# A change to a kernel

A Trainium2 kernel in raw Bass. Each change is traced through the code before it is run; then its result is given, and at the end why.

## The inputs

From the reference program:

~~~python
kernel_name = 'mk_gnn_resnorm_d4_gnn_r32_20a787'
~~~

The reference program's inputs, by name, type and shape:

~~~text
x: float32 [6250, 64]
src: int32 [100000]
dst: int32 [100000]
edge_attr_32: float32 [100000, 32]
edge_type_2: int32 [100000]
L0_gnn_relation_emb: float32 [2, 64]
L0_gnn_att_w: float32 [128, 1]
L0_gnn_att_b: float32 [1]
L0_gnn_W_w: float32 [64, 64]
L0_gnn_W_b: float32 [64]
L1_gnn_W_std: float32 [64, 64]
L1_gnn_a_src_std: float32 [64]
L1_gnn_a_dst_std: float32 [64]
L1_gnn_b_std: float32 [64]
L1_gnn_W_skip: float32 [128, 64]
L1_gnn_a_src_skip: float32 [64]
L1_gnn_a_dst_skip: float32 [64]
L1_gnn_b_skip: float32 [64]
L2_gnn_Wq: float32 [64, 64]
L2_gnn_bq: float32 [64]
L2_gnn_Wk: float32 [64, 64]
L2_gnn_bk: float32 [64]
L2_gnn_Wf: float32 [64, 64]
L2_gnn_bf: float32 [64]
L3_gnn_Wq: float32 [3, 64, 64]
L3_gnn_Wk: float32 [3, 64, 64]
L3_gnn_Wv: float32 [3, 64, 64]
L3_gnn_Wo: float32 [3, 64, 64]
L3_gnn_We: float32 [3, 32, 4]
L3_gnn_Wem: float32 [3, 160, 32]
L3_gnn_bem: float32 [3, 32]
L3_gnn_gn: float32 [3, 64]
L3_gnn_bn: float32 [3, 64]
L3_gnn_ge: float32 [3, 32]
L3_gnn_be: float32 [3, 32]
~~~

## The kernel

This version passes the check below. Parts that the changes do not touch are left out, as marked.

~~~python
from contextlib import ExitStack, contextmanager
import math
import numpy as np
import concourse.bass as bass
from concourse import mybir
F32 = mybir.dt.float32
I32 = mybir.dt.int32
BF16 = mybir.dt.bfloat16
ALU = mybir.AluOpType
ACT = mybir.ActivationFunctionType
AX = mybir.AxisListType
P = 128
N, E, D, DE, NH = 6250, 100000, 64, 32, 4
C = -(-N // P)
NP = P * C
K = 28
CHUNKS = 28
KT = K * CHUNKS
EP = P * KT
LOOPS = CHUNKS // 2
BIG = 1.0e30
REP = 4
# ... lines 23 to 74 left out
    def sbuf(self, name, shape, dtype=F32):
        return self.ctx.enter_context(scratch(self.nc, name, shape, dtype))
# ... lines 77 to 99 left out
def edge_rows(dram):
    return dram[0:EP, :].rearrange("(p k) w -> p k w", p=P)
def edge_rows_after(dram, n):
    return dram[n:EP + n, :].rearrange("(p k) w -> p k w", p=P)
# ... lines 104 to 119 left out
def start(nc, g, a):
    with phase(nc) as ph:
# ... lines 122 to 126 left out
        banks = ph.psum("banks", [P, 8, 512])[:]
        ph.now = ph.block(drained=False)
        ready = prepare(nc, g, a, ph, banks, work, halves, later["b_rows"])
        layer0_edges(nc, g, a, ph, banks, later, ready)
def prepare(nc, g, a, ph, banks, tiles, halves, b_rows):
# ... lines 132 to 150 left out
    sums = ph.sbuf("sums", [P, 4, C])
# ... lines 152 to 159 left out
    ps_hist, ps_cum, ps_tot, ps_w = (banks[:, i] for i in range(2, 6))
# ... lines 161 to 164 left out
    def _(sp):
        sp.dma_start(dst_i, a["dst_ext"]).then_inc(s["dst_loaded"], 16)
        sp.dma_start(src_i, a["src_pad"]).then_inc(s["loaded"], 16)
        sp.dma_start(typ_i, a["type_pad"]).then_inc(s["loaded"], 16)
        sp.dma_start(g.x[:], node_rows(a["x_pad"])).then_inc(s["loaded"], 16)
        sp.dma_start(gat_wT[:], a["gat_wT"]).then_inc(s["loaded"], 16)
        sp.dma_start(gat_a[:], a["gat_a"]).then_inc(s["loaded"], 16)
        sp.dma_start(g.gat_w[:, 0, 0:D], a["gat_w_skip"]).then_inc(s["loaded"], 16)
        sp.dma_start(g.gat_w[0:D, 1, 0:D], a["gat_w_std"]).then_inc(s["loaded"], 16)
        sp.wait_ge(s["dst_loaded"], 16)
        sp.wait_ge(s["loaded"], 16 * LOADS)
# ... lines 176 to 179 left out
    def _(act):
# ... lines 181 to 188 left out
        act.dma_start(g.d_b1[0:EP, :].rearrange("(p k) w -> p (k w)", p=P), zeros[:, 0:KT]).then_inc(s["zeroed"], 16)
        n = 1
        for d in (g.d_b1, g.d_b64, g.d_b96):
            act.dma_start(d[EP:EP + 2 * K, :], zeros[0:2 * K, 0:d.shape[1]]).then_inc(s["zeroed"], 16)
            n += 1
        for d in (g.d_e66, g.d_e72):
            w = d.shape[1]
            act.dma_start(d[EP + 1:, :], zeros[:, 0:w]).then_inc(s["zeroed"], 16)
            act.dma_start(d[EP:EP + 1, 0:w], empty[0:1, 72 - w:72]).then_inc(s["zeroed"], 16)
# ... lines 198 to 214 left out
    def _(v):
# ... lines 216 to 231 left out
        with v.Fori(0, LOOPS) as t:
            for b in range(2):
                cols = bass.ds((2 * t + b) * K, K)
# ... lines 235 to 249 left out
        nc.vector.tensor_copy(sums[:, 0], count[:]).then_inc(s["ready"], 1)
# ... lines 251 to 262 left out
        nc.vector.tensor_copy(g.idx_first[:], sums[:, 3]).then_inc(s["firsts_ready"], 1)
# ... lines 264 to 272 left out
        v.wait_ge(s["loaded"], 16 * LOADS)
# ... lines 274 to 310 left out
    def _(pe):
        for b in range(2):
            pe.sem_inc(s["onehot_used"][b], 1)
        pe.wait_ge(s["dve_link"], 1)
        nc.tensor.matmul(ps_hist[:, 0:C], zero_hot[:], zero_hot[:, 0:C], start=True, stop=False)
        with pe.Fori(0, LOOPS) as t:
            for b in range(2):
                pe.wait_ge(s["onehot_ready"][b], t + 1)
                for k in range(K):
                    mm = nc.tensor.matmul(ps_hist[:, 0:C], lo_hot[:, b, :, k], hi_hot[:, b, :, k],
                                          start=False, stop=False)
                mm.then_inc(s["onehot_used"][b], 1)
# ... lines 323 to 326 left out
        nc.tensor.matmul(ps_tot[:, 0:C], g.ones[:], sums[:, 0], start=True, stop=True).then_inc(s["pe_done"], 1)
        pe.wait_ge(s["keys_set"], 1)
        nc.tensor.transpose(ps_turn, flat(set_row[:]), g.ident[:]).then_inc(s["keys_turned"], 1)
        pe.wait_ge(s["loaded"], 16 * LOADS)
# ... lines 331 to 337 left out
def layer0_edges(nc, g, a, ph, banks, tiles, ready):
# ... lines 339 to 341 left out
    SG_BANKS = len(SG)
# ... lines 343 to 346 left out
    b_rows, pairs, earlier, sums = (tiles[n] for n in "b_rows pairs earlier sums".split())
# ... lines 348 to 359 left out
    prime = ph.sbuf("prime", [1, 2 * REP])
    ps_key, ps_sum, ps_same = (banks[:, 0], banks[:, 1]), banks[:, 2:2 + SG_BANKS], (banks[:, 6], banks[:, 7])
# ... lines 362 to 366 left out
    def _(sp):
        sp.dma_start(relw[:], a["rel_rows"].partition_broadcast(P)).then_inc(s["loaded"], 16)
        sp.dma_start(att_b[:], a["att_b"].partition_broadcast(P)).then_inc(s["loaded"], 16)
        sp.wait_ge(s["x_spread"], 16 * C)
        with sp.Fori(0, LOOPS) as t:
            for b in range(2):
                cols = bass.ds((2 * t + b) * K, K)
                sp.wait_ge(s["b_turned"], 2 * t + b + 1)
                sp.dma_start(b_rows[:, 1 - b], edge_rows_after(g.d_b64, K)[:, cols, :]).then_inc(s["b_loaded"][1 - b], 16)
    @block.vector
    def _(v):
        nc.vector.memset(ps_same[0][:, 0:MASK_ROWS * K], 0.0)
        nc.vector.memset(mask_rows(ps_same[1])[:, :, 0:1], 0.0).then_inc(s["zeros_set"], 1)
# ... lines 380 to 382 left out
        v.wait_ge(s["loaded"], 32)
# ... lines 384 to 394 left out
        v.sem_inc(s["seed_taken"], 1)
        with v.Fori(0, LOOPS) as t:
            for b in range(2):
                chunk = 2 * t + b
                link = Link(v, s["dve_link"], chunk * LINKS)
                cols = bass.ds(chunk * K, K)
                v.wait_ge(s["pairs_used"][b], t + 1)
                nc.vector.tensor_copy(key_f[:, b], g.key[:, cols]).then_inc(s["keys_f"], 1)
# ... lines 403 to 432 left out
                nc.vector.tensor_copy(idx[:, b], idx_f[:]).then_inc(s["idx_ready"][b], 1)
                assert link.n == LINKS, link.n
    @block.tensor
    def _(pe):
        for b in range(2):
            pe.sem_inc(s["pairs_used"][b], 1)
        with pe.Fori(0, LOOPS) as t:
            for b in range(2):
                chunk = 2 * t + b
                pe.wait_ge(s["keys_f"], chunk + 1)
                for i, (k0, k1) in enumerate(KG):
                    if i >= 2:
                        pe.wait_ge(s["pairs_ready"], len(KG) * chunk + i - 1)
                    for k in range(k0, k1):
                        mm = nc.tensor.matmul(ps_key[i % 2][:, (k - k0) * P:(k - k0 + 1) * P],
                                              key_f[:, b, k:k + 1].to_broadcast([P, P]), g.ident[:],
                                              start=True, stop=True)
                    mm.then_inc(s["keys_turned"], 1)
# ... lines 451 to 453 left out
                for i, (k0, k1) in enumerate(SG):
                    for k in range(k0, k1):
                        mm = nc.tensor.matmul(ps_sum[:, i, (k - k0) * D:(k - k0 + 1) * D],
                                              pairs[:, b, k, :], b_f[:, b, :, k], start=True, stop=True)
                mm.then_inc(s["pairs_used"][b], 1)
    @block.scalar
    def _(act):
        act.sem_inc(s["sums_copied"], 1)
        act.sem_inc(s["b_turned"], 1)
        def turn_b(chunk, b, loads):
            nc.scalar.copy(mask_rows(ps_same[b])[:, :, 1:], mid(g.same[:, bass.ds(chunk * K + 1, K - 1)], MASK_ROWS))
            act.wait_ge(s["b_loaded"][b], 16 * loads)
            nc.scalar.copy(b_f[:, b], b_rows[:, b].rearrange("p k f -> p f k")).then_inc(s["b_turned"], 1)
# ... lines 467 to 470 left out
        nc.scalar.copy(b_f[:, 0], b_rows[:, 0].rearrange("p k f -> p f k")).then_inc(s["b_turned"], 1)
        with act.Fori(0, LOOPS) as t:
            for b in range(2):
# ... lines 474 to 479 left out
                for i, (k0, k1) in enumerate(SG):
                    cp = nc.scalar.copy(flat(sums[:, b, k0:k1, :]), ps_sum[:, i, 0:(k1 - k0) * D])
                cp.then_inc(s["sums_copied"], 1)
    @block.gpsimd
    def _(gp):
        for b in range(2):
            for r in range(REP):
                gp.dma_start(prime[0:1, REP * b + r:REP * b + r + 1], g.d_x[0:1, 0:1]).then_inc(added[b][r], 16)
        gp.wait_ge(ready["b_zeroed"], 16)
        gp.wait_ge(ready["firsts_ready"], 1)
        gp.wait_ge(ready["loaded"], 16 * 7)
# ... lines 491 to 494 left out
        with gp.Fori(0, LOOPS) as t:
            for b in range(2):
                chunk = 2 * t + b
                gp.wait_ge(s["idx_ready"][b], t + 1)
                gp.wait_ge(s["sums_copied"], chunk + 2)
                for k in range(K):
# ... lines 501 to 505 left out
                    gp.sem_inc(s["pool_steps"], 1)
                    gp.indirect_dma_start(g.d_acc[r][:, :], offset(idx[:, b, k:k + 1]), sums[:, b, k, :], None,
                                          compute_op=ALU.add).then_inc(added[b][r], 16)
        for r in range(REP):
            for b in range(2):
                gp.wait_ge(added[b][r], 16 * (PER * LOOPS + 1))
        gp.wait_ge(s["x_spread"], 16 * C)
NG = 7
GC = C // NG
# ... lines 515 to 518 left out
STEPS = AHEAD + CHUNKS
# ... lines 520 to 522 left out
def edge_tiles(kind, update=False, clear=None, **_):
    X = COLS.get(kind, 0)
    H = NH if kind == "multi" else 1
    R = D + 2 * H
    TW = {"gat": D + 2, "dot": 2 * D, "multi": 2 * D + DE if update else 2 * D}[kind]
    BW = {"gat": 1, "dot": D, "multi": D + DE if update else D}[kind]
    EW = DE if kind == "multi" else 1
    tiles = dict(b_rows=[P, K, BW], b_f=[P, 2, BW, K], values=[P, 2, R, K], state=[P, 2, K, R],
# ... lines 531 to 536 stand in the diff
def widen_maxima(nc, out, maxima, width, heads):
    nc.vector.tensor_copy(out[:, 0:width].rearrange("p (h d) -> p h d", h=heads), bc(maxima, width // heads))
    return nc.vector.tensor_copy(out[:, width:width + heads], maxima)
def edges(nc, g, ph, banks, rows, tiles, ready, kind, a=None, update=False, clear=None):
    H = NH if kind == "multi" else 1
    FZ = D + H
    R = FZ + H
    table = {"gat": g.d_t66, "dot": g.d_t128, "multi": g.d_t160 if update else g.d_t128}[kind]
# ... lines 545 to 547 left out
    spread = {"gat": g.d_b1, "dot": g.d_b64, "multi": g.d_b96 if update else g.d_b64}[kind]
    BW = spread.shape[1]
    seed0 = D + 1 if kind == "gat" else 0
    states = g.d_e72 if kind == "multi" else g.d_e66
    multi = kind == "multi"
# ... lines 553 to 559 stand in the diff
    HF = D // H
    if multi:
        FR = HF // 2
        SCANS = [(h * HF + f, h * HF + f + FR, h * FR) for h in range(H) for f in range(0, HF, FR)]
    else:
        FR = FZ // 2 + 1
        SCANS = [(0, FR, 0), (FR, FZ, 0)]
    FA = SCANS[len(SCANS) // 2 - 1][1]
    LINES = [(k, k + K // 4) for k in range(0, K, K // 4)]
# ... lines 569 to 579 stand in the diff
    idx = ph.sbuf("idx", [P, 2, K], I32)
    given = ph.sbuf("given", [P, FZ])
    maxima = ph.sbuf("maxima", [P, H, K + 1])
    logits = ph.sbuf("logits", [P, H, K])
# ... lines 584 to 593 stand in the diff
    if X:
        member = ph.sbuf("member", [P, X, SET])
        hot, keys, found = tiles["hot"], tiles["keys"], tiles["found"]
# ... lines 597 to 609 stand in the diff
    block = ph.now
    def pairs(eng, body):
        with eng.Fori(0, LOOPS - 1 if X else LOOPS) as t:
            for b in range(2):
                body(t, b, True)
        if X:
            for b in range(2):
                body(LOOPS - 1, b, False)
    def step_keys(n):
        return g.d_key[bass.ds((n - 1) * X * P, X * P)].partition_broadcast(P)
# ... lines 620 to 628 stand in the diff
                sp.wait_ge(s["hot_made"], X * (n - 2))
            sp.dma_start(keys[:, n % 2], step_keys(n)).then_inc(s["keys_loaded"][n % 2], 16)
        if clear is not None:
            sp.wait_ge(s["zeros_set"], 1)
        sp.wait_ge(ready["spread_done"], 16 * C)
        for c in range(2):
            if c:
                sp.wait_ge(s["b_turned"], c)
            sp.dma_start(b_rows[:], edge_rows(spread)[:, c * K:c * K + K, :]).then_inc(s["b_loaded"], 16)
        def one(t, b, more):
            chunk = 2 * t + b
            cols = bass.ds(chunk * K, K)
            if multi:
                if update:
                    sp.wait_ge(s["e_stored"][b], 16 * (t + 1))
                sp.sem_inc(s["sp_steps"], 1)
# ... lines 645 to 650 stand in the diff
                sp.dma_start(keys[:, b], step_keys(chunk + AHEAD + 4)).then_inc(s["keys_loaded"][b], 16)
            if clear is not None:
                sp.dma_start(edge_rows(clear)[:, cols, :], zeros[:]).then_inc(s["e_stored"][b], 16)
            if kind == "dot":
# ... lines 655 to 666 stand in the diff
            gp.wait_ge(s["rows_used"][b], t + 1)
            gp.wait_ge(s["idx_ready"][b], t + 1)
            gp.sem_inc(s["pool_steps"], 1)
            for k in range(columns):
                gp.indirect_dma_start(rows[:, b, k, :], None, table[:, :],
                                      offset(idx[:, b, k:k + 1])).then_inc(s["gathered"][b], 16)
# ... lines 673 to 675 left out
        with gp.Fori(1 if X else 0, LOOPS) as t:
# ... lines 677 to 680 left out
        gp.wait_ge(s["gathered"][0], 16 * (KG * LOOPS - X * AHEAD))
        gp.wait_ge(s["gathered"][1], 16 * KG * LOOPS)
    @block.scalar
    def _(act):
        def turn_e(n):
            for half, (q0, q1) in enumerate(HALVES):
                act.wait_ge(s["e_turned"], 2 * n + half + 1)
# ... lines 688 to 693 stand in the diff
        for b in range(2):
# ... lines 695 to 706 stand in the diff
            chunk = 2 * t + b
            cols = bass.ds(chunk * K, K)
            if not update:
                act.wait_ge(s["spread_done"], (PARTS + 1) * (chunk + 1))
                widen_mask((chunk + 1) * K)
            if multi and not update:
                turn_e(chunk)
            if update:
                act.wait_ge(s["pre_ready"], chunk + 1)
                nc.scalar.activation(norm, norm, ACT.Gelu_apprx_tanh).then_inc(s["gelu_done"], 1)
                act.wait_ge(s["centred"], chunk + 1)
# ... lines 718 to 729 stand in the diff
                nc.scalar.activation(keep_z[:, :, 1:], factors[:, 0, :, 1:], ACT.Exp)
            nc.scalar.activation(first_f[:], factors[:, 0, :, 0], ACT.Exp).then_inc(s["exps_done"], 1)
# ... lines 732 to 739 stand in the diff
            act.wait_ge(s["states_half"], chunk + 1)
            nc.scalar.copy(state[:, b, :, 0:FA], values[:, b, 0:FA, :].rearrange("p f k -> p k f"))
            act.wait_ge(s["states_done"], chunk + 1)
            nc.scalar.copy(state[:, b, :, FA:], values[:, b, FA:, :].rearrange("p f k -> p k f")).then_inc(s["states_turned"], 1)
            act.wait_ge(s["states_turned"], chunk + 3)
            act.dma_start(edge_rows(states)[:, cols, :], state[:, b]).then_inc(s["stored"][b], 16)
        pairs(act, one)
        act.wait_ge(s["tails_shifted"], 1)
        nc.scalar.activation(flat(fac[:]), flat(fac[:]), ACT.Exp).then_inc(s["tails_exp"], 1)
        for b in range(2):
# ... lines 750 to 755 stand in the diff
            for i in range(X):
                if not first:
                    pe.wait_ge(s["cols_taken"], X * (n - 2) + i + 1)
                pe.wait_ge(s["hot_made"], X * (n - 1) + i + 1)
                for j in range(SETS):
                    mm = nc.tensor.matmul(ps_cols[i], hot[:, place, i, j, :],
                                          flat(g.proj[:, j * SET:(j + 1) * SET, :]),
                                          start=j == 0, stop=j == SETS - 1)
                mm.then_inc(s["cols_done"], 1)
        if X:
# ... lines 766 to 769 left out
            with pe.Fori(0, LOOPS - 1) as t:
                for b in range(2):
                    columns(2 * t + b + AHEAD + 3, 1 - b)
        def join_tails():
            pe.wait_ge(s["tails_wide"], 1)
            nc.tensor.transpose(ps_t[0:FZ, 0:P], g.tail[:, 0:FZ], g.ident[:])
            nc.tensor.transpose(ps_t[0:FZ, P:2 * P], wide[:], g.ident[:]).then_inc(s["tails_turned"], 1)
            pe.wait_ge(s["tails_joined"], 1)
            nc.tensor.transpose(ps_b[:, 0:FZ], sm[:, 0:P], g.ident[0:FZ, 0:FZ])
            nc.tensor.transpose(ps_b[:, FZ:2 * FZ], mx[:, 0:P], g.ident[0:FZ, 0:FZ]).then_inc(s["tails_given"], 1)
# ... lines 780 to 786 stand in the diff
                    pe.wait_ge(s["e_copied"], 2 * n + 1)
                for q in range(q0, q1):
# ... lines 789 to 837 stand in the diff
    def _(v):
        def one_hots(place, loads):
            v.wait_ge(s["keys_loaded"][place], 16 * loads)
# ... lines 841 to 851 left out
        for b in range(2):
            nc.vector.tensor_copy(idx[:, b], g.src[:, b * K:b * K + K]).then_inc(s["idx_ready"][b], 1)
        for b in range(2):
            v.sem_inc(s["rows_used"][b], 1)
        if X:
# ... lines 857 to 862 left out
            for n in range(AHEAD):
                pick(n + 1, rows[:, 0, KG - X * (AHEAD - n):K - X * (AHEAD - n), :], link)
# ... lines 865 to 872 left out
        if multi:
            nc.vector.memset(keep_z[:, :, 0:1], 0.0)
        nc.vector.memset(same_w[:, :, 0:1], 0.0).then_inc(s["state_init"], 1)
# ... lines 876 to 884 stand in the diff
                first = b_f[:, b, :, 0]
                nc.vector.scalar_tensor_tensor(first, before, g.same[:, bass.ds(start, 1)], first,
                                               ALU.mult, ALU.add).then_inc(s["spread_done"], 1)
# ... lines 888 to 890 left out
            mask = ps_same[:, 0:PW * K]
# ... lines 892 to 894 left out
        if X:
            pick(AHEAD + 1, rows[:, 0, KG:K, :], link)
            one_hots((AHEAD + 3) % 2, (AHEAD + 4) // 2)
        def one(t, b, more):
            chunk = 2 * t + b
            link = Link(v, s["dve_link"], chunk * LINKS)
            G, B, V = rows[:, b], b_f[:, b].rearrange("p f k -> p k f"), values[:, b]
# ... lines 902 to 905 left out
            v.wait_ge(s["gathered"][b], 16 * (KG * (t + 1) - (X * AHEAD if b == 0 else 0)))
            nc.vector.tensor_copy(idx[:, b], g.src[:, bass.ds((chunk + 2) * K, K)]).then_inc(s["idx_ready"][b], 1)
            if update:
                e = e_rows[:, b]
# ... lines 910 to 915 stand in the diff
                                               ALU.mult, ALU.add).then_inc(s["centred"], 1)
                spread_next(2)
                v.wait_ge(s["squared"], chunk + 1)
                link(nc.vector.tensor_reduce(stat[:, 1], sq[:], AX.X, ALU.add))
                nc.vector.tensor_scalar(stat[:, 1], stat[:, 1], 1.0 / DE, 1e-5, ALU.mult, ALU.add).then_inc(s["var_ready"], 1)
                v.wait_ge(s["centred"], chunk + 1)
                link(nc.vector.tensor_tensor(norm, norm, mid(gs[:, 0], K), ALU.mult))
                v.wait_ge(s["rooted"], chunk + 1)
                link(nc.vector.reciprocal(stat[:, 1], stat[:, 1]))
                link(nc.vector.tensor_tensor(norm, norm, bc(stat[:, 1], DE), ALU.mult))
                nc.vector.tensor_tensor(e, norm, mid(gs[:, 1], K), ALU.add).then_inc(s["e_ready"][b], 1)
            if kind == "gat":
                link(nc.vector.tensor_tensor(logits[:, 0], G[:, :, D], B[:, :, 0], ALU.add))
                spread_next(0)
                link(nc.vector.scalar_tensor_tensor(logits[:, 0], logits[:, 0], 0.2, logits[:, 0], ALU.mult, ALU.max))
            else:
                for i, (q0, q1) in enumerate(LINES):
                    last = nc.vector.tensor_tensor(prod[:, q0:q1], G[:, q0:q1, k0:k0 + D], B[:, q0:q1, 0:D], ALU.mult)
                    if update and i < 3:
                        spread_next(PARTS - 3 + i)
                link(last)
                link(nc.vector.tensor_reduce(logits[:].rearrange("p h k -> p k h"),
                                             prod[:].rearrange("p k (h d) -> p k h d", h=H), AX.X, ALU.add))
                if kind == "dot":
# ... lines 940 to 949 stand in the diff
                                                    ALU.add, ALU.max)
            link(last)
            nc.vector.tensor_tensor(factors[:, 1], logits[:], maxima[:, :, 1:], ALU.subtract)
            link(nc.vector.tensor_tensor(factors[:, 0], maxima[:, :, 0:K], mid(cut_c, H), ALU.add))
            nc.vector.tensor_tensor(factors[:, 0], factors[:, 0], maxima[:, :, 1:], ALU.subtract).then_inc(s["logits_done"], 1)
            if kind != "gat" and not update:
# ... lines 956 to 963 left out
            nc.vector.tensor_tensor(V[:, 0:D, :].rearrange("p (h d) k -> p h d k", h=H),
                                    G[:, :, v0:v0 + D].rearrange("p k (h d) -> p h d k", h=H),
                                    weights.unsqueeze(2).to_broadcast([P, H, HF, K]),
                                    ALU.mult).then_inc(s["rows_used"][b], 1)
# ... lines 968 to 972 left out
            v.wait_ge(s["rows_used"][b], t + 2)
# ... lines 974 to 1008 left out
PART_BUFS = 4
TURNS = ((0, 4), (4, GC))
assert C == NG * GC and GC <= 8
def node_tiles(kind, width=D, extra=False, w_o=None, out_w=0, out=None, **_):
    R = D + 2 * (NH if kind == "multi" else 1)
    summing = kind == "sum"
    tiles = dict(agg=[P, C, D], part=[P, PART_BUFS if summing else 1, 2, REP, GC * D if summing else 1],
# ... lines 1016 to 1021 left out
def nodes(nc, g, ph, banks, turned, tiles, kind, rows=None, bias=None, gelu=False, renew=False, w_o=None, h_norm=None, copy=None,
# ... lines 1023 to 1025 left out
    H = NH if kind == "multi" else 1
    FZ = D + H
    R = FZ + H
    states = g.d_e72 if kind == "multi" else g.d_e66
    gat, multi, summing = kind == "gat", kind == "multi", kind == "sum"
# ... lines 1031 to 1034 left out
    PARTS, BUFS = 2 * REP, PART_BUFS
# ... lines 1036 to 1075 left out
    def _(sp):
        for src, dst in ((w_o, w_o_sb), (None if from_sbuf else weights, w_sb)):
            if src is not None:
                sp.dma_start(dst[:], src).then_inc(s["loaded"], 16)
        for src, dst in ((h_norm, gs), (bias, bias_sb)):
            if src is not None:
                sp.dma_start(dst[:], src.partition_broadcast(P)).then_inc(s["loaded"], 16)
        def load_sums(j):
            for ty in range(2):
                for r in range(REP):
                    sums = table_rows(g.d_acc[r][ty * NP:(ty + 1) * NP, :])[:, slice(*groups[j]), :]
                    sp.dma_start(part[:, j % BUFS, ty, r, :].rearrange("p (c f) -> p c f", f=D),
                                 sums).then_inc(s[f"collected{j}"], 16)
# ... lines 1089 to 1091 left out
        for j, (c0, c1) in enumerate(groups if store is not None else ()):
            sp.wait_ge(s["normed"], 2 * j + 2)
            sp.dma_start(node_rows(store)[:, c0:c1, :], g.x[:, c0:c1, :]).then_inc(s["stored"], 16)
        if store is not None:
            sp.wait_ge(s["stored"], 16 * NG)
# ... lines 1097 to 1104 left out
        if loads:
            sp.wait_ge(s["loaded"], 16 * len(loads))
    @block.vector
    def _(v):
# ... lines 1109 to 1127 left out
        if loads:
            v.wait_ge(s["loaded"], 16 * len(loads))
        def finish(j):
            cols = slice(*groups[j])
            v.wait_ge(s[f"collected{j}"], 16 * (PARTS if summing else GC))
            if summing:
                sums = part[:, j % BUFS]
# ... lines 1135 to 1140 left out
                nc.vector.tensor_tensor(agg[:, cols, :].rearrange("p c f -> p (c f)"), sums[:, 0, 0],
                                        sums[:, 1, 0], ALU.add).then_inc(s["summed"], 1)
# ... lines 1143 to 1168 left out
            nc.vector.tensor_tensor(fresh[:, cols, :], own[:], mid(bias_sb[:], GC), ALU.add).then_inc(s["summed"], 1)
        def normalise(j, n=0):
            cols = slice(*groups[j])
# ... lines 1172 to 1189 left out
            nc.vector.tensor_scalar(stat[:, 1], stat[:, 1], 1.0 / D, 1e-5, ALU.mult, ALU.add).then_inc(s["var_ready"], 1)
            v.wait_ge(s["rooted"], norms * j + n + 1)
# ... lines 1192 to 1213 left out
    def _(act):
# ... lines 1215 to 1217 left out
        def functions(j):
            cols = slice(*groups[j])
# ... lines 1220 to 1222 left out
            if gelu:
                act.wait_ge(s["summed"], j + 1)
                nc.scalar.activation(fresh[:, cols, :], fresh[:, cols, :], ACT.Gelu).then_inc(s["gelu_done"], 1)
            for n in range(norms if norm else 0):
                act.wait_ge(s["var_ready"], norms * j + n + 1)
                nc.scalar.activation(stat[:, 1], stat[:, 1], ACT.Sqrt).then_inc(s["rooted"], 1)
# ... lines 1229 to 1258 left out
    def _(pe):
        if loads:
            pe.wait_ge(s["loaded"], 16 * len(loads))
        if extra or summing:
            pe.wait_ge(s["ones_set"], 1)
        for p, (step, j) in enumerate(order):
# ... lines 1265 to 1267 left out
            for i, (k0, k1) in enumerate(TURNS):
                if p:
                    pe.wait_ge(s["turn_copied"], 2 * p - 1 + i)
                for k in range(k0, k1):
                    mm = nc.tensor.transpose(ps_turn[i][0:w, (k - k0) * P:(k - k0 + 1) * P],
                                             src[:, j * GC + k, :], g.ident[:])
                mm.then_inc(s["turned"], 1)
            pe.wait_ge(s["turn_copied"], 2 * p + 2)
            if step == "mix":
                if j and summing:
                    pe.wait_ge(s["activated"], j)
                elif j:
                    pe.wait_ge(s["var_ready"], norms * (j - 1) + 1)
                for k in range(GC):
                    mm = nc.tensor.matmul(ps_mix[:, k * D:(k + 1) * D], agg_T[:, j % 2, k, :], w_o_sb[:],
                                          start=True, stop=True)
                mm.then_inc(s["mixed"], 1)
            else:
                for n, (k0, k1) in enumerate(pieces):
                    if j:
                        pe.wait_ge(s["result_copied"], NB * (j - 1) + n + 1)
                    for k in range(k0, k1):
                        mm = nc.tensor.matmul(ps_out[:, n, (k - k0) * out_w:(k - k0 + 1) * out_w],
                                              rows_T[:, j % 2, k, :], weights if from_sbuf else w_sb[:],
                                              start=True, stop=True)
                    mm.then_inc(s["multiplied"], 1)
# ... lines 1294 to 1318 left out
def layer(nc, g, node, edge=None):
    with phase(nc) as ph:
        turned, rows = ph.shared("turned", *[f for f, _ in (node_tiles(**node), edge_tiles(**edge) if edge else ({}, {}))])
        wide, chunk = ph.shared("wide", *[f for _, f in (node_tiles(**node), edge_tiles(**edge) if edge else ({}, {}))])
        banks = ph.psum("banks", [P, 8, 512])[:]
        ph.now = ph.block()
# ... lines 1325 to 1329 left out
def build(nc, a, out):
    g = Graph()
    with ExitStack() as ctx:
        def sb(name, shape, dt=F32):
            return ctx.enter_context(nc.sbuf_tensor(name, shape, dt))
        def dram(name, shape, dt=F32):
            return nc.dram_tensor(name, shape, dt, kind="Internal").ap()
        g.x, g.h = sb("x", [P, C, D]), sb("h", [P, C, D])
        g.ident, g.ones, g.iota = sb("ident", [P, P]), sb("ones", [P, P]), sb("iota", [P, P])
        g.before, g.after = sb("before", [P, P]), sb("after", [P, P])
# ... lines 1340 to 1352 left out
        g.d_x = a["x_pad"]
        g.d_acc = [dram(f"d_acc{r}", [ACC_ROWS, D]) for r in range(REP)]
        g.d_b1, g.d_b64, g.d_b96 = (dram(f"d_b{w}", [B_ROWS, w]) for w in (1, 64, 96))
        g.d_e66, g.d_e72 = (dram(f"d_e{w}", [E_ROWS, w]) for w in (66, 72))
# ... lines 1357 to 1366 stand in the diff
                       spread=(g.d_b1, D + 1, D + 2), seed=(g.d_t66, D + 2))
            std = dict(gat, weights=g.gat_w[0:D, 1, :])
            layer(nc, g, dict(kind="sum", rows=g.x, w_o=a["l0_w"], **std), dict(kind="gat"))
            with nc.Fori(0, 3):
                layer(nc, g, dict(kind="gat", rows=g.h, bias=a["b_std"], gelu=True, **std), dict(kind="gat"))
            with scratch(nc, "stacked", [P, C, 2 * D]) as stacked:
                layer(nc, g, dict(kind="gat", rows=stacked, bias=a["b_std"], gelu=True, width=2 * D,
                                  **dict(gat, weights=g.gat_w[:, 0, :])), dict(kind="gat", clear=g.d_b96))
            layer(nc, g, dict(kind="gat", rows=g.x, bias=a["b_skip"], renew=True, weights=a["l2_w"], extra=True,
                              out_w=3 * D, tables=[(g.d_t128, 0, 2 * D), (g.d_q64, 2 * D, 3 * D)],
                              spread=(g.d_b64, 2 * D, 3 * D), seed=(g.d_q64, D)), dict(kind="dot", a=a))
        layer(nc, g, dict(kind="dot", rows=g.x, copy=g.h, weights=a["l3_w0"], extra=True, out_w=192,
# ... lines 1379 to 1385 left out
        layer(nc, g, dict(kind="multi", w_o=a["w_o"][2], h_norm=a["h_norm"][2], store=out))
_OUT = ((N, D), "float32")
def lay_out(x, src, dst, edge_attr_32, edge_type_2, L0_gnn_relation_emb, L0_gnn_att_w, L0_gnn_att_b, L0_gnn_W_w,
# ... lines 1389 to 1400 left out
    L = L3_gnn_Wq.shape[0]
    l3_w = np.zeros((L, D + 1, 256), f)
    w_em = np.zeros((L, P, P), f)
    e_norm = np.zeros((L, 2, DE), f)
    w_e = np.zeros((L, P, 16), f)
# ... lines 1406 to 1415 left out
    l3_w0 = np.zeros((D + 1, 192), f)
    l3_w0[0:D] = l3_w[0, 0:D, 32:224]
    l2_w = np.zeros((D + 1, 192), f)
    for j, (w, b) in enumerate(((L2_gnn_Wk, L2_gnn_bk), (L2_gnn_Wf, L2_gnn_bf), (L2_gnn_Wq, L2_gnn_bq))):
        l2_w[0:D, 64 * j:64 * j + 64], l2_w[D, 64 * j:64 * j + 64] = w, b
    return {
        "x_pad": padded(x, (NP, D)),
        "dst_ext": np.stack([ids[p * KT:p * KT + KT + 2] for p in range(P)]),
        "src_pad": padded(src, (EP,), NP - 1).reshape(P, KT),
        "type_pad": padded(edge_type_2, (EP,)).reshape(P, KT),
        "edge_pad": padded(edge_attr_32, (EP, DE)),
        "rel_rows": np.concatenate([L0_gnn_att_w.reshape(2, D), L0_gnn_relation_emb]),
        "att_b": L0_gnn_att_b,
        "l0_w": np.concatenate([L0_gnn_W_w.T, L0_gnn_W_b[None]]),
        "gat_w_skip": L1_gnn_W_skip, "gat_w_std": L1_gnn_W_std,
# ... lines 1431 to 1437 stand in the diff
    import concourse.bacc as bacc
    from concourse.bass_utils import run_bass_kernel_spmd
    laid = {k: np.ascontiguousarray(v) for k, v in lay_out(**{k: np.asarray(v) for k, v in inputs.items()}).items()}
# ... lines 1441 to 1447 left out
    return np.ascontiguousarray(r.results[0]["out_0"][0:N])
~~~

## The check

Each version is built for the chip and then run in the instruction-level simulator with its race detector on. The run must end, and the outputs must be finite and agree with the reference within bounds. A version can fail by a data race, a semaphore race, a deadlock, NaN or inf, wrong values, a read of memory that it has not written, or a refusal by the build. The simulator fills memory that was never written with NaN and refuses most reads of bytes that still belong to an earlier tile.

## Change 1, to the kernel above

~~~diff
--- before.py
+++ after.py
@@ -531,6 +531,8 @@
                  prod=[P, K, D if kind != "gat" else 1], e_rows=[P, 2, K, EW],
                  e_T=[P, K // 4 if kind == "multi" else 1, P], sq=[P, K, EW],
                  zeros=[P, K if clear is not None else 1, 96])
+    if kind == "multi":
+        tiles.update(em_rows=[P, 1, K, EW], em_out=[P, K, EW])
     if X:
         tiles.update(hot=[P, 2, X, SETS, P], keys=[P, 2, X, P], found=[P, X, SET, TW])
     return dict(rows=[P, 2, K, TW]), tiles
@@ -553,7 +555,6 @@
     EW = DE if multi else 1
     G4 = K // 4
     HALVES = ((0, 4), (4, G4))
-    turns = 2 if update else 1
     MR = min(BW, MASK_ROWS)
     PARTS = BW // MR
     PW = MR
@@ -569,11 +570,11 @@
     X = COLS.get(kind, 0)
     KG = K - X
     s = ph.signals("pool_steps sp_steps we_read state_init dve_link logits_done exps_done loaded e_turned e_copied "
-                   "we_product pre_ready gelu_done centred squared var_ready rooted tail_saved "
+                   "we_product we_ready em_copied norm_filled pre_ready gelu_done centred squared var_ready rooted tail_saved "
                    "b_loaded b_turned spread_done mask_ready factors_wide states_done states_turned zeros_set "
                    "states_half tails_wide tails_turned join_link tails_shifted tails_exp tails_joined tails_given "
                    "hot_made cols_done cols_taken first_copied first_link",
-                   "idx_ready e_loaded gathered rows_used stored e_ready e_stored keys_loaded", "edge_")
+                   "idx_ready e_loaded gathered rows_used stored e_ready e_stored keys_loaded em_loaded em_stored", "edge_")
     rows = rows["rows"]
     b_rows, b_f, values, state, prod, e_rows, e_T, sq, zeros = (
         tiles[n] for n in "b_rows b_f values state prod e_rows e_T sq zeros".split())
@@ -584,10 +585,10 @@
     factors = ph.sbuf("factors", [P, 2, H, K])
     first_f = ph.sbuf("first_f", [P, H])
     stat = ph.sbuf("stat", [P, 2, K])
-    w_em = ph.sbuf("w_em", [P, P if update else 1])
-    w_e = ph.sbuf("w_e", [P, 16])
+    w_cat = ph.sbuf("w_cat", [P, 16 + P])
+    we_rows = ph.sbuf("we_rows", [P, K, NH])
     gs = ph.sbuf("gs", [P, 2, DE])
-    prime = ph.sbuf("prime", [1, 4])
+    prime = ph.sbuf("prime", [1, 5])
     wide = ph.sbuf("tail_maxima", [P, FZ])
     mx, sm = ph.sbuf("mx", [FZ, P + 1]), ph.sbuf("sm", [FZ, P + 1])
     fac = ph.sbuf("fac", [FZ, 2, P])
@@ -597,13 +598,17 @@
         first_rows = g.row.rearrange("p (s c) -> p s c", c=SET)[:, :, 0]
         ps_first = banks[:, 0, 0:SETS]
         ps_cols = [banks[:, 1 + i, 0:SET * TW] for i in range(X)]
-    ps_eT, ps_em, ps_we, ps_same, ps_w, ps_keep = (
-        banks[:, 0], banks[:, 1:3], banks[:, 3], banks[:, 5, 256:] if X else banks[:, 4], banks[:, 5], banks[:, 6:8])
+    ps_eT, ps_em, ps_both, ps_same, ps_w, ps_keep = (
+        banks[:, 0], banks[:, 1:3], banks[:, 1:4], banks[:, 5, 256:] if X else banks[:, 4], banks[:, 5], banks[:, 6:8])
     same_w = ps_same[:, 0:MR * K].rearrange("p (f k) -> p f k", k=K)
     weights = ps_w[:, 0:H * K].rearrange("p (h k) -> p h k", k=K)
     keep_z = ps_w[:, H * K:2 * H * K].rearrange("p (h k) -> p h k", k=K)
     keep = flat(ps_keep)[:, 0:(H * FR if multi else FR) * K].rearrange("p (f k) -> p f k", k=K)
     ps_t, ps_b = banks[:, 3, 0:2 * P], banks[:, 3, 2 * P:2 * P + 2 * FZ]
+    THIRDS = [(i, q, min(q + 3, G4)) for i, q in enumerate(range(0, G4, 3))]
+    def product(i, q0, q1):
+        return ps_both[:, i, 0:(q1 - q0) * (16 + P)].rearrange("p (q x) -> p q x", x=16 + P)
+    em_rows, em_out = (tiles[n] for n in ("em_rows", "em_out")) if multi else (None, None)
     norm = ps_em.rearrange("p a x -> p (a x)")[:, 0:K * DE].rearrange("p (k f) -> p k f", f=DE)
     def e_columns(b, q):
         return e_rows[:, b, 4 * q:4 * q + 4, :].rearrange("p k f -> p (k f)")
@@ -620,9 +625,11 @@
     @block.sync
     def _(sp):
         if multi:
-            sp.dma_start(w_e[:], a["w_e"]).then_inc(s["loaded"], 16)
+            sp.dma_start(w_cat[:], a["w_cat"]).then_inc(s["loaded"], 16)
+            if not update:
+                sp.dma_start(g.d_em[EP:EP + K, :], g.d_edge[0:K, :]).then_inc(s["em_stored"][1], 16)
             if update:
-                sp.dma_start(w_em[:], a["w_em"]).then_inc(s["loaded"], 16)
+                sp.dma_start(em_rows[:, 0], edge_rows(g.d_em)[:, 0:K, :]).then_inc(s["em_loaded"][0], 16)
                 sp.dma_start(gs[:], a["e_norm"].partition_broadcast(P)).then_inc(s["loaded"], 16)
         for n in range(1, AHEAD + 4 if X else 1):
             if n > 2:
@@ -645,6 +652,10 @@
                 sp.dma_start(e_rows[:, b], edge_rows(g.d_edge)[:, cols, :]).then_inc(s["e_loaded"][b], 16)
             sp.wait_ge(s["b_turned"], chunk + 2)
             sp.dma_start(b_rows[:], edge_rows_after(spread, 2 * K)[:, cols, :]).then_inc(s["b_loaded"], 16)
+            if update:
+                sp.sem_inc(s["sp_steps"], 1)
+                sp.wait_ge(s["norm_filled"], chunk + 1)
+                sp.dma_start(em_rows[:, 0], edge_rows_after(g.d_em, K)[:, cols, :]).then_inc(s["em_loaded"][0], 16)
             if X and more:
                 sp.sem_inc(s["sp_steps"], 1)
                 sp.wait_ge(s["hot_made"], X * (chunk + AHEAD + 2))
@@ -655,12 +666,11 @@
                 sp.dma_start(edge_rows(g.d_edge)[:, cols, :],
                              edge_rows(a["edge_pad"])[:, cols, :]).then_inc(s["e_stored"][b], 16)
         pairs(sp, one)
+        if multi and not update:
+            sp.wait_ge(s["em_stored"][1], 16)
         if kind == "dot" or clear is not None:
             for b in range(2):
                 sp.wait_ge(s["e_stored"][b], 16 * LOOPS)
-        if update:
-            sp.wait_ge(s["e_stored"][0], 16 * (LOOPS + 1))
-            sp.dma_start(e_rows[:, 0], edge_rows(g.d_edge)[:, 0:K, :]).then_inc(s["e_loaded"][0], 16)
     @block.gpsimd
     def _(gp):
         def gather(t, b, columns):
@@ -688,6 +698,19 @@
                 nc.scalar.copy(flat(e_T[:, q0:q1, :]), ps_eT[:, 0:(q1 - q0) * P]).then_inc(s["e_copied"], 1)
         def widen_mask(start):
             nc.scalar.copy(same_w[:, :, 1:], mid(g.same[:, bass.ds(start + 1, K - 1)], MR)).then_inc(s["mask_ready"], 1)
+        def save_product(chunk, cols):
+            act.wait_ge(s["em_stored"][0], 16 * (chunk + 1))
+            act.wait_ge(s["we_product"], chunk + 1)
+            for i, q0, q1 in THIRDS:
+                cp = nc.scalar.copy(we_rows[:, 4 * q0:4 * q1, :].rearrange("p (q k) h -> p q (k h)", k=4),
+                                    product(i, q0, q1)[:, :, 0:16])
+            cp.then_inc(s["we_ready"], 1)
+            for i, q0, q1 in THIRDS:
+                cp = nc.scalar.copy(em_out[:, 4 * q0:4 * q1, :].rearrange("p (q k) f -> p q k f", k=4),
+                                    product(i, q0, q1)[:, :, 16:].rearrange("p q (k f) -> p q k f", k=4))
+            cp.then_inc(s["em_copied"], 1)
+            act.wait_ge(s["em_copied"], chunk + 2)
+            act.dma_start(edge_rows(g.d_em)[:, cols, :], em_out[:]).then_inc(s["em_stored"][0], 16)
         def turn_b(chunk, b):
             act.wait_ge(s["b_loaded"], 16 * (chunk + 1))
             nc.scalar.copy(b_f[:, b], b_rows[:].rearrange("p k f -> p f k")).then_inc(s["b_turned"], 1)
@@ -695,12 +718,13 @@
             act.dma_start(prime[0:1, b:b + 1], g.d_x[0:1, 0:1]).then_inc(s["stored"][b], 16)
             if update:
                 act.dma_start(prime[0:1, 2 + b:3 + b], g.d_x[0:1, 0:1]).then_inc(s["e_stored"][b], 16)
+        if multi:
+            act.dma_start(prime[0:1, 4:5], g.d_x[0:1, 0:1]).then_inc(s["em_stored"][0], 16)
         act.wait_ge(s["state_init"], 1)
         widen_mask(0)
         for b in range(2):
             turn_b(b, b)
         if update:
-            turn_e(0)
             act.wait_ge(s["spread_done"], PARTS + 1)
             widen_mask(K)
         def one(t, b, more):
@@ -718,12 +742,14 @@
                 nc.scalar.activation(sq[:], norm, ACT.Square).then_inc(s["squared"], 1)
                 act.wait_ge(s["var_ready"], chunk + 1)
                 nc.scalar.activation(stat[:, 1], stat[:, 1], ACT.Sqrt).then_inc(s["rooted"], 1)
-                turn_e(2 * chunk + 1)
+                turn_e(chunk)
                 act.wait_ge(s["e_ready"][b], t + 1)
                 act.dma_start(edge_rows(g.d_edge)[:, cols, :], e_rows[:, b]).then_inc(s["e_stored"][b], 16)
             if update:
                 act.wait_ge(s["spread_done"], (PARTS + 1) * (chunk + 2))
                 widen_mask((chunk + 2) * K)
+            if multi:
+                save_product(chunk, cols)
             act.wait_ge(s["logits_done"], chunk + 1)
             nc.scalar.activation(weights, factors[:, 1], ACT.Exp)
             if multi:
@@ -732,8 +758,6 @@
             for h in range(H):
                 wide = nc.scalar.activation(keep[:, h * FR:(h + 1) * FR, 1:], mid(factors[:, 0, h, 1:], FR), ACT.Exp)
             wide.then_inc(s["factors_wide"], 1)
-            if update:
-                turn_e(2 * chunk + 2)
             act.wait_ge(s["spread_done"], (PARTS + 1) * (chunk + 1) + 1)
             turn_b(chunk + 2, b)
             act.wait_ge(s["stored"][b], 16 * (t + 1))
@@ -750,6 +774,8 @@
             act.wait_ge(s["stored"][b], 16 * (LOOPS + 1))
             if update:
                 act.wait_ge(s["e_stored"][b], 16 * (LOOPS + 1))
+        if multi:
+            act.wait_ge(s["em_stored"][0], 16 * (CHUNKS + 1))
     @block.tensor
     def _(pe):
         def columns(n, place, first=False):
@@ -780,7 +806,7 @@
         if not multi:
             join_tails()
             return
-        pe.wait_ge(s["loaded"], 16 * (3 if update else 1))
+        pe.wait_ge(s["loaded"], 16 * (2 if update else 1))
         def turn(n, b):
             for half, (q0, q1) in enumerate(HALVES):
                 if half:
@@ -789,49 +815,39 @@
                     mm = nc.tensor.transpose(ps_eT[:, (q - q0) * P:(q - q0 + 1) * P],
                                              e_columns(b, q), g.ident[:])
                 mm.then_inc(s["e_turned"], 1)
-        def old_product(chunk, b, round_):
-            pe.wait_ge(s["e_loaded"][b], 16 * (round_ + 1))
-            turn(2 * chunk, b)
+        def sums(chunk, b, round_):
+            pe.wait_ge(s["em_copied"], chunk + 1)
             pe.wait_ge(s["spread_done"], (PARTS + 1) * (chunk + 1))
             for i, (q0, q1) in enumerate(HALVES):
                 nc.tensor.matmul(ps_em[:, i, 0:(q1 - q0) * P], g.ident[:],
                                  b_f[:, b, D:D + DE, 4 * q0:4 * q1].rearrange("p f k -> p k f"), start=True, stop=False)
-            for q in range(G4):
-                if q % 4 == 0:
-                    pe.wait_ge(s["e_copied"], 4 * chunk + q // 4 + 1)
-                nc.tensor.matmul(ps_em[:, q // 4, (q % 4) * P:(q % 4 + 1) * P], e_T[:, q, :],
-                                 w_em[:], start=False, stop=False)
-        def add_rows(b, round_):
+            pe.wait_ge(s["em_loaded"][0], 16 * (chunk + 1))
+            for i, (q0, q1) in enumerate(HALVES):
+                mm = nc.tensor.matmul(ps_em[:, i, 0:(q1 - q0) * P], g.ident[:], em_rows[:, 0, 4 * q0:4 * q1, :],
+                                      start=False, stop=False)
+            mm.then_inc(s["norm_filled"], 1)
             pe.wait_ge(s["gathered"][b], 16 * KG * (round_ + 1))
             for i, (q0, q1) in enumerate(HALVES):
                 mm = nc.tensor.matmul(ps_em[:, i, 0:(q1 - q0) * P], g.ident[:], rows[:, b, 4 * q0:4 * q1, 0:DE],
                                       start=False, stop=True)
             mm.then_inc(s["pre_ready"], 1)
-        if update:
-            old_product(0, 0, 0)
         with pe.Fori(0, LOOPS) as t:
             for b in range(2):
                 chunk = 2 * t + b
                 if update:
-                    add_rows(b, t)
+                    sums(chunk, b, t)
                     pe.wait_ge(s["e_ready"][b], t + 1)
-                    turn(2 * chunk + 1, b)
                 else:
                     pe.wait_ge(s["e_loaded"][b], 16 * (t + 1))
-                    turn(chunk, b)
-                pe.wait_ge(s["we_read"], chunk + 1)
-                for q in range(G4):
-                    if q % 4 == 0:
-                        pe.wait_ge(s["e_copied"], 2 * (turns * chunk + turns - 1) + q // 4 + 1)
-                    mm = nc.tensor.matmul(ps_we[:, q * 16:(q + 1) * 16], e_T[:, q, :], w_e[:],
-                                          start=True, stop=True)
+                turn(chunk, b)
+                pe.wait_ge(s["em_copied"], chunk + 1)
+                for i, q0, q1 in THIRDS:
+                    for q in range(q0, q1):
+                        if q % 4 == 0:
+                            pe.wait_ge(s["e_copied"], 2 * chunk + q // 4 + 1)
+                        mm = nc.tensor.matmul(ps_both[:, i, (q - q0) * (16 + P):(q - q0 + 1) * (16 + P)], e_T[:, q, :], w_cat[:],
+                                              start=True, stop=True)
                 mm.then_inc(s["we_product"], 1)
-                if update:
-                    old_product(chunk + 1, 1 - b, t + b)
-        if update:
-            for i, (q0, q1) in enumerate(HALVES):
-                nc.tensor.matmul(ps_em[:, i, 0:(q1 - q0) * P], g.ident[:], rows[:, 0, 4 * q0:4 * q1, 0:DE],
-                                 start=False, stop=True)
         join_tails()
     LINKS = {"gat": 6, "dot": 7, "multi": 12 if update else 6}[kind] + (2 if X else 0)
     @block.vector
@@ -876,9 +892,10 @@
         for b in range(2):
             v.sem_inc(s["states_turned"], 1)
         v.sem_inc(s["we_read"], 1)
+        v.sem_inc(s["em_copied"], 1)
         v.wait_ge(s["state_init"], 1)
         if update:
-            v.wait_ge(s["loaded"], 48)
+            v.wait_ge(s["loaded"], 32)
         def spread_part(chunk, b, start, i, before):
             if i == 0:
                 v.wait_ge(s["b_turned"], chunk + 1)
@@ -910,6 +927,7 @@
                 spread_next(0)
                 spread_next(1)
                 v.wait_ge(s["gelu_done"], chunk + 1)
+                v.wait_ge(s["e_loaded"][b], 16 * (t + 1))
                 link(nc.vector.tensor_tensor(norm, norm, e, ALU.add))
                 link(nc.vector.tensor_reduce(stat[:, 0], norm, AX.X, ALU.add))
                 nc.vector.scalar_tensor_tensor(norm, bc(stat[:, 0], DE), -1.0 / DE, norm,
@@ -940,10 +958,9 @@
                     link(nc.vector.scalar_tensor_tensor(logits[:, 0], logits[:, 0], 0.2, logits[:, 0],
                                                         ALU.mult, ALU.max))
             if multi:
-                v.wait_ge(s["we_product"], chunk + 1)
-                nc.vector.scalar_tensor_tensor(
-                    logits[:], logits[:], 0.25, ps_we[:, 0:K * NH].rearrange("p (k h) -> p h k", h=NH),
-                    ALU.mult, ALU.add).then_inc(s["we_read"], 1)
+                v.wait_ge(s["we_ready"], chunk + 1)
+                nc.vector.scalar_tensor_tensor(logits[:], logits[:], 0.25, we_rows[:].rearrange("p k h -> p h k"),
+                                               ALU.mult, ALU.add).then_inc(s["we_read"], 1)
                 v.wait_ge(s["we_read"], chunk + 2)
             for h in range(H):
                 last = nc.vector.tensor_tensor_scan(maxima[:, h, 1:], cut_c, logits[:, h], maxima[:, h, 0:1],
@@ -1357,10 +1374,11 @@
         g.d_t66, g.d_t128, g.d_t160 = (dram(f"d_t{w}", [NP, w]) for w in (66, 128, 160))
         g.d_q64, g.d_q96 = dram("d_q64", [NP, 64]), dram("d_q96", [NP, 96])
         g.d_edge = dram("d_edge", [EP, DE])
+        g.d_em = dram("d_em", [EP + K, DE])
         g.d_key = dram("d_key", [(STEPS + 1) * PICKED * P])
         start(nc, g, a)
         def w_edges(i):
-            return {k: a[k][i] for k in ("w_e", "w_em", "e_norm")}
+            return {k: a[k][i] for k in ("w_cat", "e_norm")}
         with scratch(nc, "proj", [P, C, D + 2]) as proj:
             g.proj = proj
             gat = dict(out=proj, out_w=D + 2, from_sbuf=True, tables=[(g.d_t66, 0, D + 2)],
@@ -1431,7 +1449,7 @@
         "gat_wT": np.concatenate([L1_gnn_W_skip.T, L1_gnn_W_std.T], 1),
         "gat_a": np.stack([L1_gnn_a_src_skip, L1_gnn_a_dst_skip, L1_gnn_a_src_std, L1_gnn_a_dst_std], 1),
         "b_std": L1_gnn_b_std, "b_skip": L1_gnn_b_skip,
-        "l2_w": l2_w, "l3_w0": l3_w0, "l3_w": l3_w, "w_e": w_e, "w_em": w_em, "e_norm": e_norm,
+        "l2_w": l2_w, "l3_w0": l3_w0, "l3_w": l3_w, "w_cat": np.concatenate([w_e, np.roll(w_em, -1, 0)], 2), "e_norm": e_norm,
         "w_o": L3_gnn_Wo, "h_norm": np.stack([L3_gnn_gn, L3_gnn_bn], 1),
     }
 def kernel(**inputs):
~~~

### Trace

1. Hunks in order.
- `edge_tiles`: adds `em_rows` [P,1,28,32] and `em_out` [P,28,32], 3584 B per partition each.
- `turns` is dropped. New signals are `we_ready`, `em_copied`, `norm_filled`, `em_loaded[2]` and `em_stored[2]`.
- `w_cat` [P,144] replaces `w_e` and `w_em`. `we_rows` [P,28,4] is new and `prime` grows to 5 columns.
- PSUM: `ps_both` covers banks 1 to 3, and `THIRDS` and `product` slice it.
- SP: loads `w_cat`, copies K rows into `d_em[EP:]`, prefetches `em_rows`, adds a tail wait and drops the extra `e_rows` load.
- ACT: adds `save_product`, a fifth prime and an end wait. `turn_e` now runs once per chunk.
- PE: `sums` replaces `old_product` and `add_rows`. One turn and one joint product run per chunk, and the trailing matmuls go.
- DVE: adds an `em_copied` increment, an `e_loaded` wait and a read of `we_rows`.
- `build` and `lay_out`: add `d_em` [EP+K,32] and `w_cat` with `np.roll(w_em,-1,0)`.

2. Shapes. `G4` = 7 gives `THIRDS` (0,0,3), (1,3,6), (2,6,7). The widest third is 3*144 = 432 fp32, inside a 512-column bank. Each matmul has 144 moving columns and goes to a single bank. `em_rows[:, 0, 0:16, :]` is 512 columns and `em_rows[:, 0, 16:28, :]` is 384, matching the two banks of `ps_em`. ACT reads PSUM and writes SBUF, which is legal. `we_rows` takes (q k) in the order of the 16 columns (k h), the order the old view had. The SBUF total cannot be formed from the printed lines.

3. Is `e_copied` counted correctly? `turn(chunk, b)` makes two `e_turned` increments and `turn_e(chunk)` makes two `e_copied` increments. The product waits at q=0 for 2*chunk+1 and at q=4 for 2*chunk+2. For chunk 0 these are 1 and 2; for chunk 13, 27 and 28; for chunk 27, 55 and 56. The next turn overwrites `ps_eT` only after PE has passed the second of these. `e_T` is rewritten by ACT only after `save_product` waited `we_product`. These counts agree.

4. Can PE write banks 1 to 3 while another engine uses them? DVE puts 1 into `em_copied`, and ACT adds 1 per chunk on its last copy. `sums(c)` waits c+1, so all copies of c-1 are done. The joint product of c in an update layer comes after `e_ready[b]`, DVE's last read of `norm`. In the first multi layer `norm` is unused. For c=0 the wait for 1 can only be met by DVE, because ACT's increment needs `we_product` from behind that wait. Bank 3 is used again in `join_tails` after `tails_wide`. DVE's printed chunk path depends on ACT factors issued after `save_product`, though the tail lines are left out.

5. Accumulation. `sums` starts each bank once with `start=True` over its full width, then adds `em_rows` and the gathered rows. The PSUM page of the Trainium skill says a first matmul clears the whole bank's bits. Nothing else opens a group there between these three, so the sum is intact. The product matmuls all start fresh and accumulate nothing.

6. `we_rows` and `em_out` reuse. ACT rewrites `we_rows` for c+1 after waiting `logits_done` c+1, which follows DVE's `we_read` wait. `em_out` is rewritten after `em_stored[0]` reaches 16*(c+1): the prime plus c stores. The store waits `em_copied` c+2, namely 1 plus c+1. The final wait 16*29 covers the prime and 28 stores. Both buffers are guarded.

7. `e_rows`. DVE now waits `e_loaded[b]` 16*(t+1) before adding `e`. ACT stores after `turn_e(chunk)`, so `e_stored[b]` also implies that PE's transposes have read the slot. SP's reload waits `e_stored[b]` 16*(t+1). All 14 loads per slot are awaited, so removing the extra `e_rows[:, 0]` load and its consumer is consistent.

8. Can the new SP wait deadlock? For chunk 0, SP loads `e_rows`, waits `b_turned` 2 (prologue) and `norm_filled` 1. PE's `sums(0)` needs `em_copied` 1, `spread_done` for chunk 0, and `em_loaded` 16 from the SP prologue. All exist earlier. For chunk 13, `norm_filled` 14 needs `em_loaded` 16*14: the prologue load plus those of chunks 0 to 12. ACT's `spread_done` wait before `save_product` is met by DVE parts that lie before its `we_ready` wait. No cycle appears.

9. `d_em` ordering. The load of rows for c+1 is issued at chunk c. Their overwrite in `save_product(c+1)` follows `we_product`, hence `sums(c+1)`, which waited for that load. At chunk 27 the read is partition p+1's chunk 0, stored at chunk 0 and known complete to ACT at chunk 1. For partition 127 it is `d_em[EP:EP+K]`, written in the first multi layer and awaited through `em_stored[1]`. The source bytes are therefore written and ordered.

10. Weights. The roll gives layer 0's product `w_em[1]` and layer 1's `w_em[2]`, used one layer later; the last layer's product is never used. The layer calls and the packing of `w_em` are left out, but the printed shift is consistent.

11. Who waits for the last `em_rows` load? SP runs `sp.dma_start(em_rows[:, 0], edge_rows_after(g.d_em, K)...)` for all 28 chunks, plus one prologue load: 29 loads, final value 464. The only wait is PE's `pe.wait_ge(s["em_loaded"][0], 16 * (chunk + 1))` with maximum 16*28 = 448. At chunk 27 SP waits `norm_filled` 28, which PE raises after that last wait, and then issues load 29. SP's tail waits concern `em_stored[1]` in the first layer and `e_stored` for other kinds. In an update layer nothing follows. ACT's end waits cover `stored`, `e_stored` and `em_stored`, never `em_loaded`. Unlike `b_rows`, whose loads 29 and 30 are consumed by `turn_b(chunk + 2, b)`, load 29 has no consumer.

12. What does that meet? The DMA page says only the full completion count means the data landed. The edge signals and `em_rows` belong to the phase. Waits start again from fixed values, also in layers inside `nc.Fori(0, 3)`, so the semaphores must be reset between phases. That reset is not ordered with the 16 increments of load 29. The code of `phase` is left out; only an awaiting of DMA traffic there would hide this.

13. Weighing. Counts, banks and shapes hold in steps 2 to 10. The outstanding load is certain in every update layer. The semaphore clear at the phase's end is expected to be met before its memory is reused, so a semaphore race is forecast ahead of a data race. The residual doubt is the unseen phase exit.

Verdict before the run: it fails with a semaphore race (chance of passing: 27 in 100).

### Result

The version failed with a semaphore race.

~~~text
SemaphoreRace: Pool (I-12503) clears semaphore 216:edge_em_loaded0 from 464 to 0 but is not ordered after these increments of it, which may then land after it:
  SP (I-11679) (incremented it to 464)
~~~

## Trying a fix

Steps 11 and 12 found it: `edge_em_loaded0` is `s["em_loaded"][0]`, SP's I-11679 is load 29 into `em_rows`, which brings it to 464, and Pool's I-12503 clears it while PE has waited for 448 only. SP, the issuer, must wait for 464 after `pairs(sp, one)`.

~~~diff
--- before.py
+++ after.py
@@ -669,4 +669,6 @@
         if multi and not update:
             sp.wait_ge(s["em_stored"][1], 16)
+        if update:
+            sp.wait_ge(s["em_loaded"][0], 16 * (CHUNKS + 1))
         if kind == "dot" or clear is not None:
             for b in range(2):
~~~

The prologue load and 28 loop loads give 16 * 29 = 464, so the wait is met exactly and covers both the increments and the write to `em_rows`. It follows the last load and gates nothing inside the loop, so no cycle arises. The other new counts close: `em_stored[0]` at 464, `em_stored[1]` at 16, `e_loaded[b]` at 224. The remaining risk is a value fault or race that the first message hid, or one in left-out lines. Chance of passing: 88 in 100.

The patched version passed the check.

The run confirms that the wait for 464 closes the race and that nothing hidden behind it fails the check; the patched version was not run on a chip. The patch cures the fault and keeps the whole change; only SP's finish now depends on load 29. "SP, the issuer, must wait" is too narrow: PE could wait for 464 after its loop instead. A last trip that issues no load 29 would cure it as well, since nothing reads that load.

## Why change 1 failed

The rule comes from the message: every earlier increment must be ordered before the clear. The DMA page of the Trainium skill adds that only the full completion count shows that the data landed. Before the change, the extra `e_rows` load of the update layer had a reader: the last `old_product` waited for it on PE. The change removes that load with its reader, but the new `em_rows` prefetch has an extra load of its own, and that one has no waiter.

On a chip a late increment could leave the cleared semaphore nonzero. The load is issued well before the layer ends, so this would be rare (not run), but no printed line excludes it.

The trace in hindsight. The forecast was right, and by the real cause. Step 11 decided it, and its counts hold on a recount, as does its remark that `turn_b` consumes all 30 `b_rows` loads.

Step 12 inferred the clear between phases while `phase` was left out; the message confirms a clear by Pool. Step 10 rested on the left-out packing of `w_em`, and step 2 left the space open. The patched version passes with both unchanged, so neither fails the check.

To carry over. When a change adds a prefetch with a prologue load plus one load per trip, compare the total increments with the largest value any engine waits for. A last load that SP issues, as here, needs a waiter before its semaphore is cleared, even if its data is never used; a load that nobody reads can also be left out.
